# A change to a kernel

A Trainium2 kernel in raw Bass. Each change is traced through the code before it is run; then its result is given, and at the end why.

## The inputs

The reference program's inputs, by name, type and shape:

~~~text
x: float32 [8, 256, 128]
ctx_768: float32 [8, 256, 96]
L0_xattn_W_Q: float32 [128, 128]
L0_xattn_W_K: float32 [96, 128]
L0_xattn_W_V: float32 [96, 128]
L0_xattn_W_O: float32 [128, 128]
L0_xattn_ln_lat_g: float32 [128]
L0_xattn_ln_lat_b: float32 [128]
L0_xattn_ln_in_g: float32 [96]
L0_xattn_ln_in_b: float32 [96]
L0_ffn_W_r: float32 [128, 128]
L0_ffn_W_k: float32 [128, 128]
L0_ffn_W_v: float32 [128, 128]
L0_ffn_mu_r: float32 [128]
L0_ffn_mu_k: float32 [128]
L1_xattn_Wq: float32 [128, 128]
L1_xattn_bq: float32 [128]
L1_xattn_Wk: float32 [96, 128]
L1_xattn_bk: float32 [128]
L1_xattn_Wv: float32 [96, 128]
L1_xattn_bv: float32 [128]
L1_xattn_W1: float32 [128, 256]
L1_xattn_b1: float32 [256]
L1_xattn_W2: float32 [256, 128]
L1_xattn_b2: float32 [128]
L1_ffn_router_w: float32 [8, 128]
L1_ffn_w_gate: float32 [8, 256, 128]
L1_ffn_w_up: float32 [8, 256, 128]
L1_ffn_w_down: float32 [8, 128, 256]
L2_xattn_Wq: float32 [128, 128]
L2_xattn_bq: float32 [128]
L2_xattn_Wk: float32 [96, 128]
L2_xattn_bk: float32 [128]
L2_xattn_Wv: float32 [96, 128]
L2_xattn_bv: float32 [128]
L2_xattn_Wo: float32 [128, 128]
L2_xattn_bo: float32 [128]
L2_ffn_ln_g: float32 [128]
L2_ffn_ln_b: float32 [128]
L2_ffn_rW: float32 [128, 8]
L2_ffn_rb: float32 [8]
L2_ffn_W1: float32 [8, 128, 256]
L2_ffn_b1: float32 [8, 256]
L2_ffn_W2: float32 [8, 256, 128]
L2_ffn_b2: float32 [8, 128]
L3_xattn_ln1_g: float32 [128]
L3_xattn_ln1_b: float32 [128]
L3_xattn_ln2_g: float32 [96]
L3_xattn_ln2_b: float32 [96]
L3_xattn_Wq: float32 [128, 128]
L3_xattn_bq: float32 [128]
L3_xattn_Wk: float32 [96, 128]
L3_xattn_bk: float32 [128]
L3_xattn_Wv: float32 [96, 128]
L3_xattn_bv: float32 [128]
L3_xattn_Wo: float32 [128, 128]
L3_xattn_bo: float32 [128]
L3_ffn_gate_w: float32 [8, 128]
L3_ffn_w1: float32 [8, 128, 128]
L3_ffn_w2: float32 [8, 128, 128]
L3_ffn_w3: float32 [8, 128, 128]
L3_ffn_w1s: float32 [1, 128, 128]
L3_ffn_w2s: float32 [1, 128, 128]
L3_ffn_w3s: float32 [1, 128, 128]
~~~

## The kernel

This version passes the check below. Parts that the changes do not touch are left out, as marked.

~~~python
from contextlib import ExitStack
import math
import concourse.bass as bass
from concourse import mybir
import numpy as np
F32 = mybir.dt.float32
BF16 = mybir.dt.bfloat16
I32 = mybir.dt.int32
ALU = mybir.AluOpType
ACT = mybir.ActivationFunctionType
AX = mybir.AxisListType.X
P = 128
B = 8
T = 256
D = 128
C = 96
NT = B * T // P
EPS = 1e-5
NBLK = 4
BLK = B * T // NBLK
BT = BLK // P
E = 8
HEADS = {"att0": 8, "att1": 16, "att2": 8}
SLOTS = {
    "att0": [(0, 0), (0, 1), (1, 0), (1, 1), (0, 2), (2, 0)],
    "att1": [(0, 0), (0, 1), (1, 0), (1, 1), (0, 2), (2, 0), (1, 2), (2, 1), (2, 2)],
    "att2": [(0, 0), (0, 1), (1, 0), (1, 1), (0, 2), (2, 0)],
}
TWO_ONES = float(np.array([0x3F803F80], np.uint32).view(np.float32)[0])
MAXROW = 96
PACKS = {
    "consts": [("ident", 128), ("index", 8), ("upper", 128), ("iota", 128), ("earlier", 64), ("fulls", 8)],
    "att0": [("wq", 128), ("wk", 128), ("wv", 128), ("xg", 1), ("xb", 1), ("cg", 1), ("cb", 1), ("wo", 128)],
    "ffn0": [("wr", 128), ("wk", 128), ("wv", 128), ("mur", 1), ("muk", 1)],
    "att1": [("wq", 128), ("wk", 128), ("wv", 128), ("bq", 1), ("bk", 1), ("bv", 256),
             ("w1", 256), ("b1", 2), ("w2", 256), ("bo", 128)],
    "moe1": [("router", 8), ("experts", 6144)],
    "att2": [("wq", 128), ("wk", 128), ("wv", 128), ("bq", 1), ("bk", 1), ("bv", 128), ("wo", 128), ("bo", 128)],
    "moe2": [("router", 8), ("rb", 8), ("xg", 1), ("xb", 1), ("w1", 2048), ("b1", 16), ("w2", 2048), ("b2", 128)],
    "att3": [("wq", 128), ("wk", 128), ("wv", 128), ("bq", 1), ("bk", 1), ("bv", 128), ("wo", 128), ("bo", 128),
             ("xg", 1), ("xb", 1), ("cg", 1), ("cb", 1)],
    "moe3": [("router", 8), ("w1", 9 * 128), ("w3", 9 * 128), ("w2", 9 * 128)],
}
STAGES = [s for s in PACKS if s != "consts"]
ATT = ("att0", "att1", "att2")
FLOWS = {"att0": ("att0", "att1"), "att2": ("att2",)}
EARLY = ("att2", 0)
EARLY_BEATS = [(), (), (), (0, 1), (2, 3), (4, 5), (6,), (7,)]
MOE = ("moe1", "moe2", "moe3")
SORTED = ("moe1",)
EXPERT = {"moe1": 768}
PARTS = 2
FIRST_PART = 5
PART = (range(0, 2 * FIRST_PART), range(2 * FIRST_PART, NT))
NORMED = (range(0, 8), range(8, 10), range(10, NT))
CHUNKS = ((0, 1, 2, 3), (4, 5, 6, 7), (8, 9), (10, 11, 12, 13), (14, 15))
FIRST_CHUNK = 3
def part_tiles(g):
    return E + (2 * P * len(PART[g]) - E) // P
PART_AT = (0, part_tiles(0))
TILES = (part_tiles(0), part_tiles(1))
ALL_TILES = sum(TILES)
AHEAD = 6
ALONE = (PART_AT[1] - 1, PART_AT[1])
KEPT = 4
BACK = 16
SORT_STEPS = {"stats": ((-1, 6), (0, 3)), "rstd": ((-1, 7), (0, 4)), "norm": ((-1, 9), (0, 7)), "logits": (0, 12),
              "top": (1, 1), "exp": (1, 1), "first": (1, 2), "second": (1, 3), "mark": (1, 3), "rank": (1, 7),
              "place": (1, 4), "weigh": (1, 5), "load": (2, 6)}
TURN_STEPS = ((-1, 11), (-1, 13), (0, 10))
SEND_STEPS = ((1, 4, range(0, 5)), (2, 4, range(5, 10)))
ZERO_STEPS = range(-14, -2)
ZEROINGS = len(ZERO_STEPS) + 1
SORT_BEATS = {"norm": (-1, 0), "turn": (0, 1), "logits": 2, "top": 3, "exp": 3, "first": (4, 5), "second": (6, 7),
              "mark": 7, "rank": 7, "place": (8, 9, 11), "weigh": 10}
# ... lines 76 to 81 stand in the diff
GROUP = 4
STRIP = P // GROUP
REGIONS = 2
COL_BEAT = {8: 3, 16: 6}
GROUP_LAG = 5
VALUE_BEAT = 4
NORM_BEAT = {8: 4, 16: 7}
PLACE_BEAT = {8: 5, 16: 7}
MIX_BEATS = {"stats": (5, 5), "rstd": (6, 6), "norm": (7, 10), "turn": (3, 5), "turned": (4, 6), "rk": (6, 10), "gate": (7, 11),
             "gated": (5, 6), "mixed": (6, 7)}
CHAIN = ("turn", "finish", "turn_o", "ot", "proj", "hid", "proj2", "residual")
CHAIN_BEATS = {8: (1, 2, 4, 5, 6, None, None, 7), 16: (1, 2, 4, 5, 6, 7, 9, 10)}
H = HEADS
PER_BATCH = {s: (1, 8) for s in ATT}
PER_MIX = {"ffn0": (1, 8)}
ALL_ATT = {s: (1, 8) for s in (*ATT, "att3")}
AT_ONCE = ("moe1", "moe2", "att3", "moe3")
GROUPS = {s: PART if s in SORTED else (range(0, NT - BT), range(NT - BT, NT)) for s in ("moe1", "moe2", "att3", "moe3")}
ROUTE_STEPS = {"moe1": 41, "moe2": 21, "moe3": 17}
NORM_GROUPS = {s: (len(NORMED), 1) if s in SORTED else (2, 1) for s in AT_ONCE}
CHUNKED = {s: (len(CHUNKS), 1) for s in SORTED}
EVENTS = {
    "stats_taken": {**PER_BATCH, **NORM_GROUPS},
    "moments_ready": {**PER_BATCH, **NORM_GROUPS},
    "var_ready": {**PER_BATCH, **NORM_GROUPS},
    "rstd_ready": {**PER_BATCH, **NORM_GROUPS},
    "z_ready": {**PER_BATCH, **{s: (4, 1) for s in AT_ONCE}, **CHUNKED},
    "zt_psum": {**PER_BATCH, **{s: (4, 1) for s in AT_ONCE}, **CHUNKED, "att3": (8, 1)},
    "zt_ready": {**PER_BATCH, **{s: (4, 1) for s in AT_ONCE}, **CHUNKED, "att3": (8, 1)},
    "x_plus": {"moe2": (2, 1)},
    "x_updated": {**ALL_ATT, "moe2": (8, 4), "moe3": (1, 4)},
    "joined": {s: (NT, 1) for s in SORTED},
    "qk_psum": ALL_ATT,
    "v_psum": ALL_ATT,
    "qk_ready": ALL_ATT,
    "v_ready": ALL_ATT,
    "o_ready": ALL_ATT,
    "ot_psum": ALL_ATT,
    "ot_ready": ALL_ATT,
    "proj_psum": ALL_ATT,
    "xb_ready": {s: (1, 8) for s in ("att1", "att2", "att3")},
    "qk0_ready": PER_BATCH, "qkrest_ready": PER_BATCH, "qk1_ready": PER_BATCH, "qk2_ready": PER_BATCH,
    "rows_psum": {s: (H[s], 8) for s in ATT},
    "max_done": {s: (H[s], 8) for s in ATT},
    "max_split": {s: (3, 8) for s in ATT},
    "max_ready": PER_BATCH,
    "maxt_psum": PER_BATCH,
    "maxt_ready": PER_BATCH,
    "cols_psum": {s: (H[s], 8) for s in ATT},
    "exp_ready": {s: (H[s], 8) for s in ATT},
    "av_done": {s: (H[s] // GROUP, 8) for s in ATT},
    "nd_ready": {s: (REGIONS, 8) for s in ATT},
    "nd_psum": PER_BATCH,
    "den_read": PER_BATCH,
    "hid_psum": {"att1": (1, 8)},
    "hid_ready": {"att1": (1, 8)},
    "mix_stats_taken": PER_MIX,
    "mix_moments_ready": PER_MIX,
    "mix_var_ready": PER_MIX,
    "mix_rstd_ready": PER_MIX,
    "mix_z_ready": PER_MIX,
    "mix_zt_psum": PER_MIX,
# ... lines 144 to 160 left out
    "logits_psum": {s: (2, 1) for s in MOE},
    "route_steps": {s: (2 * n, 1) for s, n in ROUTE_STEPS.items()},
    "route_exp_in": {s: (2, 1) for s in MOE},
    "route_exp": {s: (2, 1) for s in MOE},
    "weights_ready": {s: (2, 1) for s in MOE},
    "wt_psum": {s: (4, 1) for s in ("moe2", "moe3")},
    "wt_ready": {s: (4, 1) for s in ("moe2", "moe3")},
    "bias_psum": {"moe2": (4, 1)},
    "bias_added": {"moe2": (4, 1)},
    "up_psum": {"moe1": (ALL_TILES, 1), "moe2": (16, 4), "moe3": (9, 4)},
    "gate_done": {"moe1": (ALL_TILES, 1), "moe3": (9, 4)},
    "h_ready": {"moe1": (ALL_TILES, 1), "moe2": (16, 4), "moe3": (9, 4)},
    "y_psum": {"moe1": (ALL_TILES, 1), "moe2": (8, 4), "moe3": (9, 4)},
    "picked": {s: (PARTS, 1) for s in SORTED},
    "ranks_psum": {s: (PARTS, 1) for s in SORTED},
    "placed_ready": {s: (PARTS, 1) for s in SORTED},
    "experts_ready": {s: (PARTS, 1) for s in SORTED},
    "taken_psum": {s: (ALL_TILES, 1) for s in SORTED},
    "taken_ready": {s: (ALL_TILES, 1) for s in SORTED},
    "ht_psum": {s: (ALL_TILES, 1) for s in SORTED},
    "ht_ready": {s: (ALL_TILES, 1) for s in SORTED},
    "y_ready": {s: (ALL_TILES, 1) for s in SORTED},
    "zs_ready": {"moe3": (8, 4)},
}
class Counts:
    def __init__(self):
        self.base = {}
        for name, stages in EVENTS.items():
            total = 0
            for s in STAGES:
                self.base[name, s] = total
                per, steps = stages.get(s, (0, 0))
                total += per * steps
    def done(self, name, stage, b, k=None):
        if stage == "att1" and isinstance(b, int) and b < 0:
            stage, b = "att0", b + B
        per, steps = EVENTS[name][stage]
        base = self.base[name, stage]
        k = per - 1 if k is None else k
        if isinstance(b, int):
            if b < 0 or (b == 0 and k < 0 and stage != "att1"):
                return base
            if b >= steps:
                return base + per * steps
        return b * per + (base + k + 1)
def build(nc, args, out):
    counts = Counts()
    done = counts.done
    with ExitStack() as ctx:
        def sb(name, shape, dt=F32):
            return ctx.enter_context(nc.sbuf_tensor(name, shape, dt))
        sem = {name: ctx.enter_context(nc.semaphore(name)) for name in EVENTS}
        loaded = {name: ctx.enter_context(nc.semaphore(f"loaded_{name}"))
                  for name in (*PACKS, "x0", "ctx0", "x", "ctx", "ctxt")}
        stack_in = [ctx.enter_context(nc.semaphore(f"stack_in{i}")) for i in range(3)]
        maxrow_in = [ctx.enter_context(nc.semaphore(f"maxrow_in{i}")) for i in range(3)]
        const_ready = ctx.enter_context(nc.semaphore("const_ready"))
        maxrow_ones = ctx.enter_context(nc.semaphore("maxrow_ones"))
        rows_padded = ctx.enter_context(nc.semaphore("rows_padded"))
        values_padded = ctx.enter_context(nc.semaphore("values_padded"))
        wt_out = ctx.enter_context(nc.semaphore("wt_out"))
        scale_in = [ctx.enter_context(nc.semaphore(f"scale_in{i}")) for i in range(2)]
        stored = ctx.enter_context(nc.semaphore("stored"))
        zeros_made = ctx.enter_context(nc.semaphore("zeros_made"))
        zeros_out = ctx.enter_context(nc.semaphore("zeros_out"))
        sent = [ctx.enter_context(nc.semaphore(f"sent{i}")) for i in range(PARTS)]
        taken_in = [ctx.enter_context(nc.semaphore(f"taken_in{i}")) for i in range(AHEAD)]
        y_out = [ctx.enter_context(nc.semaphore(f"y_out{i}")) for i in range(KEPT)]
        back_in = [ctx.enter_context(nc.semaphore(f"back_in{i}")) for i in range(BACK)]
        x_sb = sb("x_sb", [P, NT, D])
        ctx_sb = sb("ctx_sb", [P, NT, C])
        ctxt_sb = sb("ctxt_sb", [C, B * T])
        cols = {s: sum(n for _, n in PACKS[s]) for s in PACKS}
        pack = {s: sb(f"pack_{s}", [P, cols[s]]) for s in PACKS if s not in MOE}
        moe_pack = sb("pack_moe", [P, max(cols[s] for s in MOE)])
        for s in MOE:
            pack[s] = moe_pack
        def par(stage, name, rows=P):
            at = 0
            for n, w in PACKS[stage]:
                if n == name:
                    return pack[stage][0:rows, at:at + w]
                at += w
            raise KeyError(name)
        ident = par("consts", "ident")
        ident16 = sb("ident16", [P, P], BF16)
        upper16 = sb("upper16", [P, P], BF16)
        ones16 = sb("ones16", [P, P], BF16)
        index8 = par("consts", "index")
        stats = sb("stats", [P, NT, 6])
        moments = sb("moments", [P, NT, 2])
        var_eps = sb("var_eps", [P, 2, NT])
        rstd = sb("rstd", [P, 2, NT])
        neghalf = sb("neghalf", [P, 2, NT])
        z = sb("z", [P, NT, D])
        zt = sb("zt", [P, B, 1 + T])
        ct = sb("ct", [C, 2, T])
        qk = sb("qk", [P, 2, T])
        qk_rest = sb("qk_rest", [P, 2, T])
        qk_parts = sb("qk_parts", [P, 6, T], BF16)
        values = {n: sb(f"values{n}", [P, 3, 2, n, STRIP]) for n in (8, 16)}
        stack = [sb(f"stack{i}", [P, 16, 2, T], BF16) for i in range(3)]
        negmax_of = [sb(f"negmax{i}", [P, 2, 16]) for i in range(2)]
        negmax = negmax_of[0]
        negmax_rest = sb("negmax_rest", [P, 2, 16])
        negmax_parts = sb("negmax_parts", [P, 2, 48], BF16)
        maxt = sb("maxt", [48, T], BF16)
        exps = sb("exps", [P, RING, 2 * T])
        nd = sb("nd", [P, REGIONS, T])
        rden = sb("rden", [P, 2, 16])
        o = sb("o", [P, 2, D])
        ot = sb("ot", [P, T])
        hid = sb("hid", [P, 2, T])
        xb = sb("xb", [P, 2, D])
        lg = sb("lg", [P, NT, E])
        rt = [sb(f"rt{i}", [P, NT, E]) for i in range(3)]
        rs = [sb(f"rs{i}", [P, NT]) for i in range(4)]
        weights = sb("weights", [P, NT, E])
        late8 = sb("late8", [P, BACK, P])
        wt = late8[0:E, :, :].rearrange("p n d -> p (n d)")
        back = late8
        gated = sb("gated", [P, 2, BLK])
        ht = sb("ht", [P, 2, 2, BLK])
        late = stack[0][:, :, :, :].rearrange("p h a t -> p (h a t)").bitcast(F32).rearrange("p (n t) -> p n t", t=BLK)
        scale_sb, zs = late[:, 0:2, :], late[:, 2:4, :]
        def flat(tile, at, *shape, bits=32):
            words = tile.rearrange("p h a t -> p (h a t)")[:, 2 * at:]
            n = math.prod(shape)
            words = words[:, 0:2 * n].bitcast(F32) if bits == 32 else words[:, 0:n]
            if len(shape) == 2:
                return words.rearrange("p (a b) -> p a b", a=shape[0])
# ... lines 292 to 297 left out
        placed = sb("placed", [P, 2, NT], I32)
        share = sb("share", [P, 2, NT])
        expert_at = sb("expert_at", [P, ALL_TILES], I32)
# ... lines 301 to 321 left out
        gathered = [nc.dram_tensor(f"gathered_{g}", (TILES[g] * P, D), F32, kind="Internal").ap() for g in range(PARTS)]
        averaged = {(s, g): nc.dram_tensor(f"outputs_{s}_{g}", (TILES[g] * P, D), F32, kind="Internal").ap()
                    for s in SORTED for g in range(PARTS)}
        ps = ctx.enter_context(nc.psum_tensor("ps", [P, 8, 512], F32))
# ... lines 326 to 333 left out
        def max_chain(link):
            return lambda s: [row_beats(s)[-1] + MAX_CHAIN[H[s]]["split turn copy".split().index(link)]]
        def head_number(s, a, u):
            return B * sum(H[t] for t in ATT[:ATT.index(s)]) + a * H[s] + u
# ... lines 338 to 343 left out
        def buf(s, b):
            return (B * ATT.index(s) + b) % 3
# ... lines 346 to 360 left out
        def due(flow, step, u, role, beats):
            tail, total = step[0], B * len(FLOWS[flow])
            lag, at = "pmad".index(role), 0
# ... lines 364 to 376 left out
        def chain(link):
            def beats(s):
                k = CHAIN_BEATS[H[s]][CHAIN.index(link)]
# ... lines 380 to 382 left out
            per = H[s] // GROUP // REGIONS
            return [k + 1 for k in group_beats(s)[per - 1::per]]
        def mix_step(flow, g):
            return [b if flow == "att0" and valid(b) else None for b in (g - 4, g - 5, g - 6)]
        def logits_at(s, tiles):
            if s in SORTED:
                first = GROUPS[s][0 if tiles[0] in GROUPS[s][0] else 1][0]
                return ps[:, SIDE, (tiles[0] - first) * E:(tiles[-1] + 1 - first) * E]
            bank = SIDE if tiles[0] in GROUPS[s][1] else 1 if s == "moe3" else 5
            return ps[:, bank, tiles[0] * E:(tiles[-1] + 1) * E]
        def turn_bank(s, i):
            if s in SORTED:
                return (TURN, TURN, TURN, 5, 6)[i]
            return (0, 1, 0, 6)[i] if s in MOE else (6, SIDE, 6, 6)[i]
        def chunks_of(s):
            return CHUNKS if s in SORTED else tuple(range(4 * i, 4 * i + 4) for i in range(4))
        def last_chunk(s, g):
            return [i for i, chunk in enumerate(chunks_of(s)) if chunk[-1] <= GROUPS[s][g][-1]][-1]
        def qk_bank(s, p):
            return 6 if s == EARLY[0] and p <= 1 else TURN
        def turn_event(s, i):
            return 4 if s == "att3" and i == 3 else i
        def context_event(i):
            return 4 + i if i else 3
        def wt_bank(s, i):
            return (2, 3, SIDE, SIDE)[i] if s == "moe3" else SIDE
        def mix_at(what, heads):
            return MIX_BEATS[what][heads == 16]
        def batch_before(s, b, back):
            n = B * ATT.index(s) + b - back
            return (ATT[n // B], n % B) if n >= 0 else None
        def valid(b):
            return 0 <= b < B
        def wait(eng, name, stage, b, k=None):
            value = done(name, stage, b, k)
            if isinstance(value, int) and value <= 0:
                return
            eng.wait_ge(sem[name], value)
        def before(stage):
            names = [s for s in STAGES if s != "ffn0"]
            return names[names.index(stage) - 1] if names.index(stage) else None
        def after(stage):
            return STAGES[STAGES.index(stage) + 1]
        def wait_x(eng, stage):
            prev = before(stage)
            if prev:
                eng.wait_ge(sem["x_updated"], done("x_updated", prev, 99))
        def uses(s, b):
            return [st for st in ATT for i in range(B)
                    if buf(st, i) == buf(s, b) and (ATT.index(st), i) <= (ATT.index(s), b)]
        def stack_total(s, b):
            return sum(16 * len(SLOTS[st]) for st in uses(s, b))
        def ranks_at(s, g):
            n = len(GROUPS[s][g])
            return ps[:, (0, 5)[g], 0:(n + 1) * E].rearrange("p (n e) -> p n e", e=E)
        def part_of(j):
            return int(j >= PART_AT[1])
        def serial(s, j):
            return SORTED.index(s) * ALL_TILES + j
        def ring(s, j, n):
            return serial(s, j) % n, 16 * (serial(s, j) // n + 1)
        def arrival(s, j):
            head = j if j in ALONE or j % 2 == 0 else j - 1
            same = [k for k in range(head + 1) if (k in ALONE or k % 2 == 0) and k % AHEAD == head % AHEAD]
            return head % AHEAD, 16 * len(same)
        def fetched(s, t, k):
            n = (SORTED.index(s) * NT + t) * 2 + k
            return n % BACK, 16 * (n // BACK + 1)
        def wait_outputs(eng, s, g):
            for j in range(PART_AT[g] + TILES[g] - KEPT, PART_AT[g] + TILES[g]):
                i, landed = ring(s, j, KEPT)
                eng.wait_ge(y_out[i], landed)
        def sort_at(what, tail, u):
            return SORT_STEPS[what] == (tail, u)
        def maxrow_total(s, b):
            return 16 * len(uses(s, b))
        block = ctx.enter_context(nc.Block())
        @block.sync
        def _(sp):
            xin = args["x"].rearrange("(n p) d -> p n d", p=P)
            cin = args["ctx"].rearrange("(n p) d -> p n d", p=P)
            sp.dma_start(x_sb[:, 0:2, :], xin[:, 0:2, :]).then_inc(loaded["x0"], 16)
            sp.dma_start(ctx_sb[:, 0:2, :], cin[:, 0:2, :]).then_inc(loaded["ctx0"], 16)
            for s in ("consts", "att0"):
                sp.dma_start(pack[s][:, :], args[s]).then_inc(loaded[s], 16)
            sp.dma_start(x_sb[:, 2:, :], xin[:, 2:, :]).then_inc(loaded["x"], 16)
            sp.dma_start(ctx_sb[:, 2:, :], cin[:, 2:, :]).then_inc(loaded["ctx"], 16)
            for s in ("ffn0", "att1"):
                sp.dma_start(pack[s][:, :], args[s]).then_inc(loaded[s], 16)
            sp.dma_start(ctxt_sb[:, :], args["ctxt"]).then_inc(loaded["ctxt"], 16)
            for s in ("moe1", "att2", "att3"):
                sp.dma_start(pack[s][:, 0:cols[s]], args[s]).then_inc(loaded[s], 16)
            def load_tile(s, j):
                g, (i, landed) = part_of(j), ring(s, j, AHEAD)
                if j == PART_AT[g]:
                    sp.wait_ge(sent[g], 16 * 2 * len(GROUPS[s][g]) * (SORTED.index(s) + 1))
                n = 1 if j in ALONE else 2
                if j not in ALONE and j % 2:
                    return
                if j + n > AHEAD:
                    wait(sp, "taken_psum", s, 0, j + n - 1 - AHEAD)
                at = (j - PART_AT[g]) * P
                sp.dma_start(taken[:, i:i + n, :], gathered[g][at:at + n * P, :].rearrange("(n p) d -> p n d", p=P))\
                    .then_inc(taken_in[i], 16)
            def clear_rows(n):
                count = ALL_TILES // len(ZERO_STEPS) + 1
                for g in range(PARTS):
                    lo, hi = max(n * count, PART_AT[g]), min((n + 1) * count, PART_AT[g] + TILES[g])
                    if lo < hi:
                        sp.wait_ge(zeros_made, 1)
                        at = slice((lo - PART_AT[g]) * P, (hi - PART_AT[g]) * P)
                        sp.dma_start(gathered[g][at, :].rearrange("(n p) d -> p n d", p=P),
                                     y_kept[:, 0:1, :].to_broadcast([P, hi - lo, P])).then_inc(zeros_out, 16)
            def store_output(s, j):
                i, landed = ring(s, j, KEPT)
                wait(sp, "y_ready", s, 0, j)
                at = (j - PART_AT[part_of(j)]) * P
                sp.dma_start(averaged[s, part_of(j)][at:at + P, :], y_kept[:, i, :])\
                    .then_inc(y_out[i], 16)
            for flow in FLOWS:
                if flow == "att2":
                    for j in range(ALL_TILES + AHEAD):
                        if j < ALL_TILES:
                            load_tile("moe1", j)
                        if j >= AHEAD:
                            store_output("moe1", j - AHEAD)
                for g, heads, (s, p), (sm, m), (sa, a), (sd, d), (sn, n) in steps_of(flow):
                    if valid(p):
                        nh, dh, i = H[s], D // H[s], buf(s, p)
                        if s == "att1" and p < 3:
                            sp.wait_ge(rows_padded, p + 1)
                        if (s, p) == EARLY:
                            wait(sp, "experts_ready", "moe1", 0)
                        wait(sp, "cols_psum", s, p - 3)
                        for j, (qa, kc) in enumerate(SLOTS[s]):
                            if j == 0:
                                wait(sp, "qk0_ready", s, p)
                            if j == 1:
                                wait(sp, "qk1_ready", s, p)
                            if j == 4:
                                wait(sp, "qk2_ready", s, p)
                            n = len(SLOTS[s])
                            sp.dma_start(stack[i][j:j + n * (dh - 1) + 1:n, 0:nh, :, :],
                                         qk_parts[:, qa:3 + kc + 1:3 + kc - qa, :]).then_inc(stack_in[i], 16)
                    if flow == "att0" and g in ZERO_STEPS:
                        clear_rows(g - ZERO_STEPS[0])
                    if (s, p) == EARLY:
                        wait(sp, "y_psum", "moe1", 0)
                        sp.dma_start(pack["moe2"][:, 0:cols["moe2"]], args["moe2"]).then_inc(loaded["moe2"], 16)
                    if valid(m):
                        wait(sp, "maxt_ready", sm, m)
                        wait(sp, "cols_psum", sm, m - 3)
                        i = buf(sm, m)
                        sp.dma_start(stack[i][MAXROW:MAXROW + 3, 0:H[sm], 0, :], maxt[0:3 * H[sm], :])\
                            .then_inc(maxrow_in[i], 16)
            sp.wait_ge(sem["x_updated"], done("x_updated", "moe2", 99))
            sp.dma_start(pack["moe3"][:, 0:cols["moe3"]], args["moe3"]).then_inc(loaded["moe3"], 16)
            def spread(first, last):
                at = slice(first * BLK, (last + 1) * BLK)
                wait(sp, "wt_ready", "moe3", 0, last)
                sp.dma_start(scratch[:, at], wt[:, at]).then_inc(wt_out, 16)
            spread(0, NBLK - 2)
            sp.wait_ge(wt_out, 16)
            def store(blk):
                wait(sp, "x_updated", "moe3", blk)
                sp.dma_start(out.rearrange("(n p) d -> p n d", p=P)[:, blk * BT:(blk + 1) * BT, :],
                             x_sb[:, blk * BT:(blk + 1) * BT, :]).then_inc(stored, 16)
            for blk in range(NBLK):
                if blk == 1:
                    spread(NBLK - 1, NBLK - 1)
                if blk == NBLK - 1:
                    sp.wait_ge(wt_out, 32)
                for e in range(E):
                    n = blk * E + e
                    if n >= 2:
                        wait(sp, "zs_ready", "moe3", (n - 2) // E, (n - 2) % E)
                    src = scratch[e:e + 1, blk * BLK:(blk + 1) * BLK].broadcast_to([P, BLK])
                    sp.dma_start(scale_sb[:, n % 2, :], src).then_inc(scale_in[n % 2], 16)
# ... lines 561 to 563 left out
            sp.wait_ge(stored, 16 * NBLK)
        @block.vector
        def _(dve):
# ... lines 567 to 574 left out
            def take_stats(s, n, context):
                if n < 2 and s == "att0":
                    dve.wait_ge(loaded["x" if n else "x0"], 16)
                    dve.wait_ge(loaded["ctx" if n else "ctx0"], 16)
# ... lines 579 to 606 left out
            def stats_all(s, g, tiles):
                if tiles[-1] == NT - 1:
# ... lines 609 to 632 left out
            def plus_norm(s, g):
                tiles = GROUPS[s][g]
# ... lines 635 to 680 left out
            def beat(flow, step, u):
# ... lines 682 to 698 left out
                if valid(p) and u == 1:
                    wait(dve, "qk_ready", s, p)
                    if total + tail > 0 or flow == "att2":
                        prev_s, prev_b = (s, p - 1) if p else (ATT[ATT.index(s) - 1], B - 1)
# ... lines 703 to 718 left out
                if nxt in SORTED:
# ... lines 720 to 738 left out
                elif tail == 1 and u == 6:
                    stats_all(nxt, 0, GROUPS[nxt][0])
                elif tail == 2 and u == 1:
                    apply_all(nxt, 0, GROUPS[nxt][0])
                if flow == EARLY[0] and 2 <= u < 6 and valid(total + tail + 2) and total + tail + 2 >= FETCHED_EARLY:
# ... lines 744 to 791 left out
            def single_head():
                s = "att3"
                dve.wait_ge(loaded[s], 16)
                stats_all(s, 1, GROUPS[s][1])
                apply_all(s, 1, GROUPS[s][1])
                for step in range(B + 2):
# ... lines 798 to 803 left out
                    if step >= 3 and 2 * (step - 3) in GROUPS["moe3"][0]:
# ... lines 805 to 809 left out
                    if step == B:
                        moments_all("moe3", 0, GROUPS["moe3"][0])
# ... lines 812 to 833 left out
                    if step == B:
                        apply_all("moe3", 0, GROUPS["moe3"][0])
# ... lines 836 to 838 left out
            def router_of(s, g):
                ts = slice(GROUPS[s][g][0], GROUPS[s][g][-1] + 1)
                n = len(GROUPS[s][g])
# ... lines 842 to 850 left out
            def route_logits(s, g):
                chain, over, idx, lgg, rtg, rsg, wg = router_of(s, g)
                lp = logits_at(s, GROUPS[s][g]).rearrange("p (n e) -> p n e", e=E)
                wait(dve, "logits_psum", s, 0, g)
                if s == "moe2":
                    rb = par(s, "rb").unsqueeze(1).to_broadcast([P, len(GROUPS[s][g]), E])
# ... lines 857 to 879 left out
            def route_weights(s, g):
# ... lines 881 to 892 left out
                assert s in SORTED or steps_taken[s] == (g + 1) * ROUTE_STEPS[s]
                assert s in SORTED or all(steps_taken[t] == 2 * ROUTE_STEPS[t] for t in SORTED), steps_taken
                wait(dve, "weights_ready", s, 0, g)
            def mark_picks(s, g):
# ... lines 897 to 899 left out
                n = len(GROUPS[s][g])
# ... lines 901 to 903 left out
            def place_tokens(s, g, part):
                chain, over, idx, e_all, rtg, rsg, wg = router_of(s, g)
                tiles, at = GROUPS[s][g], lists_of(s)
# ... lines 907 to 939 left out
            def join_outputs(s, t):
                for k in range(2):
                    n, landed = fetched(s, t, k)
                    dve.wait_ge(back_in[n], landed)
# ... lines 944 to 948 left out
            def beside_tile(s, j):
                at = SORT_BEATS
                if j in at["norm"]:
                    apply_all(s, len(NORMED) - 1, CHUNKS[FIRST_CHUNK + at["norm"].index(j)])
                if j == at["top"]:
                    route_logits(s, 1)
                if j in at["first"]:
                    route_pick(s, 1, (0,), at["first"].index(j))
                if j in at["second"]:
                    route_pick(s, 1, (1,), at["second"].index(j))
# ... lines 959 to 962 left out
                if j in at["place"]:
                    place_tokens(s, 1, at["place"].index(j))
                if j in JOIN_TILES:
                    join_outputs(s, JOIN_TILES.index(j))
                if j in EARLY_TILES:
                    beside_last_tiles(EARLY_TILES.index(j))
# ... lines 969 to 977 left out
            def sorted_tiles(s):
                for j in range(-2, ALL_TILES + 1):
                    if 0 <= j + 1 < ALL_TILES:
# ... lines 981 to 985 left out
                    if 0 <= j - 1:
                        i, landed = ring(s, j - 1, KEPT)
                        dve.wait_ge(sem["y_psum"], done("y_psum", s, 0, j - 1))
                        if landed > 16:
                            dve.wait_ge(y_out[i], landed - 16)
# ... lines 991 to 1025 left out
            def block_of(s, blk, first=False, final=False):
                for e in range(E):
# ... lines 1028 to 1037 left out
                    if final and s == "moe2" and e == 1:
                        stats_all("att3", 0, GROUPS["att3"][0])
                    if final and s == "moe2" and e == 3:
                        apply_all("att3", 0, GROUPS["att3"][0])
            def experts(s):
                dve.wait_ge(loaded[s], 16)
                if s in SORTED:
# ... lines 1045 to 1050 left out
                stats_all(s, 1, GROUPS[s][1])
                apply_all(s, 1, GROUPS[s][1])
# ... lines 1053 to 1091 left out
        def _(pool):
# ... lines 1093 to 1153 left out
            def attention(flow):
                first = FLOWS[flow][0]
                nxt = after(FLOWS[flow][-1])
                make_rstd(first, 0, first == "att0") if (first, 0) != EARLY else None
                pad_values() if first == "att0" else None
                total = B * len(FLOWS[flow])
                for tail, heads, (s, p), (sm, m), (sa, a), (sd, d), (sn, n) in steps_of(flow):
                    f, f1, f2 = mix_step(flow, tail + total)
                    if valid(d) and d == 0:
                        pool.wait_ge(loaded[sd], 16)
                    for u in range(heads):
                        if u == 0 and valid(n):
                            make_rstd(sn, n, sn == "att0")
                        if u == mix_at("rstd", heads) and f is not None:
                            wait(pool, "mix_moments_ready", "ffn0", f)
                            wait(pool, "mix_z_ready", "ffn0", f - 1)
                            pool.tensor_scalar(mix_var[:, :], mix_moments[:, :, 1], 1.0, EPS, ALU.mult, ALU.add)\
                                .then_inc(sem["mix_var_ready"], 1)
                            wait(pool, "mix_var_ready", "ffn0", f)
                            pool.tensor_tensor(mix_rstd[:, :], mix_var[:, :], neghalf[:, 0, 0:2], ALU.pow)\
                                .then_inc(sem["mix_rstd_ready"], 1)
                        if u == 1 and valid(p):
                            wait(pool, "qk0_ready", s, p)
                            pool.tensor_tensor(qk_rest[:, :, :], qk[:, :, :], qk_parts[:, 0:6:3, :], ALU.subtract)\
                                .then_inc(sem["qkrest_ready"], 1)
                        if u == 2 and valid(p):
                            wait(pool, "qkrest_ready", s, p)
                            pool.tensor_copy(qk_parts[:, 1:6:3, :], qk_rest[:, :, :]).then_inc(sem["qk1_ready"], 1)
                            wait(pool, "qk1_ready", s, p)
                            pool.tensor_tensor(qk_parts[:, 2:6:3, :], qk_rest[:, :, :], qk_parts[:, 1:6:3, :],
                                               ALU.subtract).then_inc(sem["qk2_ready"], 1)
                        if u == 3 and valid(d) and sd != "att0":
                            add_bias(sd, d)
                        for i in range(len(NORMED) - 1) if nxt in SORTED else ():
                            if (tail, u) == SORT_STEPS["rstd"][i]:
                                make_rstd_all(nxt, i, NORMED[i])
                        for at_tail, at_beat, tiles in SEND_STEPS if nxt in SORTED else ():
                            if (tail, u) == (at_tail, at_beat):
                                send_rows(nxt, 0, tiles)
                        b = total + tail + 3
                        if flow == EARLY[0] and u in (3, 7) and valid(b) and b >= FETCHED_EARLY:
                            for k in range(2):
                                fetch_output("moe1", 2 * b + u // 4, k)
                        if u == 5 and valid(p) and s == "att1" and p < 3:
                            wait(pool, "cols_psum", s, p - 3)
                            pool.memset(stack[buf(s, p)][0:MAXROW, 0:8, 1, :].bitcast(F32), 0.0).then_inc(rows_padded, 1)
                        for st, b, _ in due(flow, (tail, heads), u, "m", max_chain("split")):
                            split_max(st, b)
                        if u == mix_at("mixed", heads) and f2 is not None:
                            wait(pool, "gated", "ffn0", f2)
                            xs = x_sb[:, 2 * f2:2 * f2 + 2, :]
                            pool.tensor_tensor(xs, xs, gv.rearrange("p (t c) -> p t c", t=2), ALU.add)\
                                .then_inc(sem["mixed"], 1)
                    if tail == 1 and nxt not in SORTED:
                        make_rstd_all(nxt, 0, GROUPS[nxt][0])
                    if f1 is not None:
                        wait(pool, "gate_ready", "ffn0", f1)
                        wait(pool, "val_psum", "ffn0", f1 - 1)
                        pool.tensor_tensor(kact, krelu, krelu, ALU.mult).then_inc(sem["kact_ready"], 1)
            def send_rows(s, g, tiles):
                if tiles[0] == GROUPS[s][g][0]:
                    pool.wait_ge(zeros_out, 16 * ZEROINGS) if s == SORTED[0] and g == 0 else None
# ... lines 1216 to 1221 stand in the diff
                g = int(t in GROUPS[s][1])
                if t == GROUPS[s][g][0] and k == 0:
                    wait_outputs(pool, s, g)
                n, landed = fetched(s, t, k)
# ... lines 1226 to 1231 stand in the diff
                make_rstd_all(s, len(NORMED) - 1, NORMED[-1])
                send_rows(s, 1, GROUPS[s][1])
                for t in range(2 * FETCHED_EARLY):
                    for k in range(2):
                        fetch_output(s, t, k)
                    if t == 5:
                        make_rstd(EARLY[0], 0, False)
            for s in STAGES:
                if s in FLOWS:
                    attention(s)
                if s in ("ffn0", *ATT):
                    continue
                pool.wait_ge(loaded[s], 16)
                if s in SORTED:
                    sorted_tiles(s)
                    continue
                if s == "att3":
                    make_rstd_all(s, 0, GROUPS[s][0])
                make_rstd_all(s, 1, GROUPS[s][1])
                if s == "att3":
                    for d in range(B):
                        if d == B - 2:
                            make_rstd_all("moe3", 0, GROUPS["moe3"][0])
                        add_bias(s, d)
        @block.scalar
        def _(act):
            act.wait_ge(const_ready, 1)
            def copy_turned(s, p):
                wait(act, "zt_psum", s, p)
                wait(act, "qk_psum", s, p - 1)
                dst = zt[:, 0, 1:1 + T]
                if s == "att0":
                    wait(act, "v_psum", s, p - 1)
                    nc.scalar.activation(dst, ps[:, TURN, 0:T], ACT.Identity, bias=par(s, "xb"), scale=par(s, "xg"))
                    last = nc.scalar.activation(ct[:, 0, :], ps[0:C, TURN, T:2 * T], ACT.Identity, bias=par(s, "cb", C),
                                                scale=par(s, "cg", C))
                else:
                    last = nc.scalar.activation(dst, ps[:, qk_bank(s, p), 0:T], ACT.Copy)
                last.then_inc(sem["zt_ready"], 1)
            def copy_all(s, chunks=range(4)):
                if chunks[0] == 0:
                    act.wait_ge(loaded[s], 16)
                for i in chunks:
                    wait(act, "zt_psum", s, 0, turn_event(s, i))
                    wait(act, "qk_psum", before(s), 99) if s in MOE else None
                    chunk = chunks_of(s)[i]
                    dst = zt[:, chunk[0] // 2:chunk[-1] // 2 + 1, 1:1 + T]
                    src = ps[:, turn_bank(s, i), 0:len(chunk) * P].rearrange("p (b t) -> p b t", t=T)
                    if s in ("moe2", "att3"):
                        last = nc.scalar.activation(dst, src, ACT.Identity, bias=par(s, "xb"), scale=par(s, "xg"))
                    else:
                        last = nc.scalar.activation(dst, src, ACT.Copy)
                    last.then_inc(sem["zt_ready"], 1)
            def fill_stacks(i):
                rows = stack[i][64:MAXROW, 8:16, :, :].rearrange("p h a t -> p (h a t)").bitcast(F32)
                nc.scalar.activation(rows, zt[64:MAXROW, 0, 0:1].to_broadcast([MAXROW - 64, 8 * T]), ACT.Copy)
                fill_ones(i)
            def fill_ones(i):
                ones = stack[i][MAXROW:MAXROW + 3, :, 1, :].bitcast(F32)
                half = neghalf[MAXROW:MAXROW + 3, 0, 0:1].unsqueeze(2).to_broadcast([3, 16, T // 2])
                nc.scalar.activation(ones, half, ACT.Copy, scale=-2.0 * TWO_ONES).then_inc(maxrow_ones, 1)
            def beat(flow, step, u):
# ... lines 1294 to 1296 left out
                if nxt in SORTED:
                    if (tail, u) in TURN_STEPS:
                        copy_all(nxt, [TURN_STEPS.index((tail, u))])
# ... lines 1300 to 1377 left out
            def copy_max(s, m):
                wait(act, "maxt_psum", s, m)
                if (s, m) != ("att0", 0):
                    prev_s, prev_b = (s, m - 1) if m else (ATT[ATT.index(s) - 1], B - 1)
# ... lines 1382 to 1385 left out
            def route_exp(s, g):
                ts = slice(GROUPS[s][g][0], GROUPS[s][g][-1] + 1)
# ... lines 1388 to 1458 left out
            def sorted_tiles(s):
                for j in range(-2, ALL_TILES):
                    if 0 <= j + 2 < ALL_TILES:
                        act.wait_ge(sem["taken_psum"], done("taken_psum", s, 0, j + 2))
                        act.wait_ge(sem["up_psum"], done("up_psum", s, 0, j)) if j >= 0 else None
                        nc.scalar.activation(taken_t[:, j % 2, :], ps[:, 2, 0:P], ACT.Copy).then_inc(sem["taken_ready"], 1)
                    if 0 <= j + 1 < ALL_TILES:
# ... lines 1466 to 1473 left out
                    if j in SORT_BEATS["turn"]:
                        copy_all(s, [FIRST_CHUNK + SORT_BEATS["turn"].index(j)])
                    if j == SORT_BEATS["exp"]:
                        route_exp(s, 1)
                    if j in EARLY_TILES:
                        beside_last_tiles(EARLY_TILES.index(j))
# ... lines 1480 to 1506 left out
            for s in STAGES:
# ... lines 1508 to 1514 left out
                elif s in SORTED:
# ... lines 1516 to 1519 left out
        def _(pe):
# ... lines 1521 to 1529 left out
            def turn_all(s, chunks=range(4)):
                for i in chunks:
                    wait(pe, "z_ready", s, 0, i)
                    if i == 2 and s not in SORTED:
                        wait(pe, "zt_ready", s, 0, 0)
                    if s in SORTED and 0 < i < FIRST_CHUNK:
# ... lines 1536 to 1539 left out
            def logits(s, g):
                pe.wait_ge(loaded[s], 16)
                wait(pe, "zt_ready", s, 0, last_chunk(s, g))
                for t in GROUPS[s][g]:
# ... lines 1544 to 1633 left out
            def turn_averages(s, d):
                wait(pe, "nd_ready", s, d)
                wait(pe, "x_updated", s, d - 1) if d or before(s) not in SORTED else None
# ... lines 1637 to 1641 left out
            def beat(flow, step, u):
# ... lines 1643 to 1724 left out
                if nxt in SORTED:
                    if (tail, u) in TURN_STEPS:
                        wait(pe, "qk_ready", FLOWS[flow][-1], 99)
                        wait(pe, "hid_ready", FLOWS[flow][-1], B - 5 + (tail == 0))
                        turn_all(nxt, [TURN_STEPS.index((tail, u))])
# ... lines 1730 to 1845 left out
            def rank_tokens(s, g):
                n = len(GROUPS[s][g])
# ... lines 1848 to 1862 left out
            def sorted_tiles(s):
                for j in range(-2, ALL_TILES + 2):
                    if 0 <= j + 2 < ALL_TILES:
                        i = ring(s, j + 2, AHEAD)[0]
                        head, landed = arrival(s, j + 2)
                        pe.wait_ge(taken_in[head], landed)
                        pe.wait_ge(sem["taken_ready"], done("taken_ready", s, 0, j + 1)) if j >= -1 else None
                        pe.transpose(ps[:, 2, 0:P], taken[:, i, :], ident).then_inc(sem["taken_psum"], 1)
                    if 0 <= j + 1 < ALL_TILES:
# ... lines 1872 to 1878 left out
                    if 0 <= j < ALL_TILES:
# ... lines 1880 to 1884 left out
                    if 0 <= j - 1 < ALL_TILES:
# ... lines 1886 to 1892 left out
                    if j in SORT_BEATS["turn"]:
                        turn_all(s, [FIRST_CHUNK + SORT_BEATS["turn"].index(j)])
# ... lines 1895 to 1898 left out
                    if j in EARLY_TILES:
                        beside_last_tiles(EARLY_TILES.index(j))
# ... lines 1901 to 1956 left out
            for s in STAGES:
# ... lines 1958 to 1960 left out
                if before(s) in SORTED:
# ... lines 1962 to 1968 left out
                elif s in SORTED:
# ... lines 1970 to 1972 left out
def columns(inputs):
# ... lines 1974 to 1995 left out
    got["consts"] = {"ident": np.eye(P, dtype=np.float32), "index": row(np.arange(E, dtype=np.float32) - E),
# ... lines 1997 to 2029 left out
        at = 0
# ... lines 2031 to 2036 left out
def kernel(**inputs):
# ... lines 2038 to 2040 left out
    ctx = np.asarray(inputs["ctx_768"]).reshape(B * T, C)
    arrays = {"x": x.reshape(B * T, D), "ctx": ctx, "ctxt": ctx.T, **columns(inputs)}
# ... lines 2043 to 2050 left out
~~~

## The check

Each version is built for the chip and then run in the instruction-level simulator with its race detector on. The run must end, and the outputs must be finite and agree with the reference within bounds. A version can fail by a data race, a semaphore race, a deadlock, NaN or inf, wrong values, a read of memory that it has not written, or a refusal by the build. The simulator fills memory that was never written with NaN and refuses most reads of bytes that still belong to an earlier tile.

## Change 1, to the kernel above

~~~diff
--- before.py
+++ after.py
@@ -76,6 +76,9 @@
 EARLY_TILES = (34, 35, 37, 38, 40, 41, 43, 45)
 JOIN_TILES = (32, 33, 35, 36, 38, 39, 41, 42)
 FETCHED_EARLY = 4
+IN_FLIGHT = 2
+SEND_TILE = 13
+FETCH_TILE = 31
 ROW_BEATS = {8: [1, 2, 3, 4, 4, 5, 5, 6], 16: [1 + u for u in range(16)]}
 MAX_CHAIN = {8: (0, 2, 2), 16: (0, 3, 3)}
 RING = 8
@@ -1216,6 +1219,11 @@
                     wait(pool, "placed_ready", s, 0, g)
                 for t in tiles:
                     for k in range(2):
+                        n = 2 * (t - GROUPS[s][g][0]) + k
+                        if n >= IN_FLIGHT:
+                            pool.wait_ge(sent[g], 16 * (n - IN_FLIGHT + 1))
+                        if g == 1:
+                            wait(pool, "taken_psum", s, 0, SEND_TILE + n)
                         at = bass.IndirectOffsetOnAxis(ap=placed[:, k, t:t + 1], axis=0)
                         pool.indirect_dma_start(gathered[g], at, z[:, t, :], None).then_inc(sent[g], 16)
             def fetch_output(s, t, k):
@@ -1226,6 +1234,12 @@
                 if landed > 16:
                     at = 2 * (t - BACK // 2) + k
                     wait(pool, "joined", s, 0, at // 2)
+                at = 2 * t + k - IN_FLIGHT
+                if at >= 0:
+                    m, arrived = fetched(s, at // 2, at % 2)
+                    pool.wait_ge(back_in[m], arrived)
+                if t < 2 * FETCHED_EARLY:
+                    wait(pool, "taken_psum", s, 0, min(FETCH_TILE + 2 * t + k, ALL_TILES - 1))
                 at = bass.IndirectOffsetOnAxis(ap=placed[:, k, t:t + 1], axis=0)
                 pool.indirect_dma_start(back[:, n, :], None, averaged[s, g], at).then_inc(back_in[n], 16)
             def sorted_tiles(s):
~~~

### Trace

1. Hunks in order.
 - Constants: `IN_FLIGHT = 2`, `SEND_TILE = 13`, `FETCH_TILE = 31`. No memory is touched.
 - `send_rows`: before each indirect DMA, a Pool wait on `sent[g]` for `n >= 2`, and for `g == 1` a wait on `taken_psum` of tile `SEND_TILE + n`.
 - `fetch_output`: a Pool wait on the `back_in` slot of the fetch two places earlier, and for `t < 8` a wait on `taken_psum` of tile `min(31 + 2t + k, 45)`.
 - No buffer, bank, operand or DMA is added; only waits on the Pool queue.

2. Constants by hand. `part_tiles(0)` is 8 + (2560 - 8)//128 = 27 and `part_tiles(1)` is 8 + (1536 - 8)//128 = 19. So `ALL_TILES` is 46, `PART_AT` is (0, 27) and `ALONE` is (26, 27). The names are module constants defined before `build`. The waits are `wait_ge` on the issuing engine, so no operand rule is involved. `t`, `k` and `n` are Python integers, and the `n` assigned in `send_rows` is local. Closed.

3. `sent[0]` trips. The loop makes 20 DMAs for part 0, each `.then_inc(sent[g], 16)`. `SEND_STEPS` calls it with tiles 0-4 and then 5-9; `n = 2 * (t - GROUPS[s][g][0]) + k` continues across the calls, 0 to 19.
 - n = 0 and n = 1: no `sent` wait; both are issued.
 - n = 2: `pool.wait_ge(sent[g], 16 * (n - IN_FLIGHT + 1))` is `sent[0] >= 16`, with DMAs 0 and 1 issued and 32 the possible total.
 - n = 10 (t = 5, k = 0): `sent[0] >= 144`, with 160 issued.
 - n = 19: `sent[0] >= 288`, with 304 issued.
 The value never exceeds what earlier DMAs give, so this wait alone cannot hang.

4. Does `sent[0] >= 16` at n = 2 say that DMA 0 has landed? DMAs 0 and 1 are both in flight and both increment `sent[0]`. Nothing in the printed lines makes DMA 1 wait for DMA 0. The Trainium skill's DMA page states that two DMAs through one engine or queue are not ordered in completion, and that when two in flight share a semaphore, the lower wait can be met by the later one's increments; it asks for one semaphore per in-flight slot. The wait can therefore be met by DMA 0's 16, by DMA 1's 16, or by a mixture. The same holds at each later n: one of the issued DMAs may be outstanding, and which one is not fixed.

5. Is any data consumer harmed by this? The reader is SP: `sp.wait_ge(sent[g], 16 * 2 * len(GROUPS[s][g]) * (SORTED.index(s) + 1))`, which is 320 for part 0 and 192 for part 1, the full totals. So gathered rows are read only after every send has landed. No data race or wrong value follows; what is left is the wait itself, which different increments can meet. That is a semaphore race by the check's own terms.

6. Do the kernel's other DMA waits have the same form? `zeros_out` is waited at `16 * ZEROINGS`, the total for 12 clearing steps plus one split at part 27: count is 46//12 + 1 = 4, so 12 steps cover 48, and step 6 covers tiles 24-27, which crosses the boundary and makes two DMAs; 13 in all agrees. `taken_in`, `y_out` and `back_in` are rings with one semaphore per slot. `wt_out >= 16` is taken before the second `spread` is issued. The printed DMA waits checked here are full totals or single-slot counts; the new `sent` wait is neither.

7. `sent[1]`: 12 DMAs, n = 0 to 11. The same partial wait occurs, again after two are issued. The added wait is `taken_psum` of tiles 13 to 24. Can it hang, since SP's `load_tile` of tile 27 waits for `sent[1] >= 192`? Tile 24 is loaded with 25 after `taken_psum` of 25 - 6 = 19, before SP meets tile 27. SP has by then stored up to tile 20, so with `KEPT` = 4 DVE can write outputs through 24. PE transposes tile 24 at its j = 22, which needs `taken_ready` of 23. Nothing printed there needs tile 27, so this wait can be met.

8. `fetch_output`'s ring wait. For t = 1, k = 0, `at` is 0: `fetched(s, 0, 0)` gives slot 0, value 16. For t = 8, k = 0, `at` is 14: slot 14, value 16. Slot 14's next DMA is t = 15, k = 0, issued later. Each slot has one DMA in flight at its wait, so these waits are unambiguous. The later fetches made inside `attention` use the same rule. Closed by `n % BACK, 16 * (n // BACK + 1)`.

9. Fetch pacing. t = 0 waits for tile 31 and 32, t = 5 for tiles 41 and 42, t = 7 for 45 and 45. DVE joins tile 7 at `JOIN_TILES[7]` = 42, so it then depends on `taken_psum` 45, issued by PE at j = 43. ACT makes `taken_ready` 44 at its j = 42 after `up_psum` 42. Whether PE can finish j = 42 without something DVE does after the join turns on left-out lines; the tightness is noted and left open.

10. A second point in the same Pool loop: `if t == 5: make_rstd(EARLY[0], 0, False)` now stands behind `taken_psum` 42, which PE issues at j = 40. `beside_last_tiles` starts at tile 34, and `EARLY_BEATS` gives beats (0, 1) at its index 3, tile 38. If a left-out line on DVE or PE needs this `rstd_ready`, or what comes from it, by tile 38, then PE never reaches j = 40 and the engines hang. The body of `beside_last_tiles` is not printed, so this is a possible deadlock and not an established one.

11. Weighing. The partial `sent` wait is met first in program order: at n = 2 of part 0, during the last steps of the attention flow, before any tile of `moe1` is loaded. It exists on every schedule, since DMAs 0 and 1 are issued with no wait on `sent` between them. The deadlock of steps 9 and 10 lies later and rests on unseen lines. No data race follows, since SP waits for the totals. The forecast is a semaphore race on `sent[0]`; the main doubt is whether the detector takes one Pool queue's DMAs as ordered in completion, which the Trainium skill denies.

Verdict before the run: it fails with a semaphore race (chance of passing: 10 in 100).

### Result

The version failed with a semaphore race.

~~~text
SemaphoreRace: Pool (I-4224) waits for semaphore $213 sent0 >= 16, which can be met by Pool (I-4218) (incremented it to 16) and also by Pool (I-4221) (incremented it to 32): on hardware the wait may pass after either.
~~~

## Trying a fix

Steps 3 and 4 found this: at n = 2, `sent0 >= 16` (I-4224) can be met by send I-4218 or I-4221. Waiting for whole pairs removes the choice. Step 10's early `make_rstd` likely also waits too late, so it moves to t = 2.

~~~diff
--- before.py
+++ after.py
@@ -1221,6 +1221,6 @@
                     for k in range(2):
                         n = 2 * (t - GROUPS[s][g][0]) + k
-                        if n >= IN_FLIGHT:
-                            pool.wait_ge(sent[g], 16 * (n - IN_FLIGHT + 1))
+                        if n and n % IN_FLIGHT == 0:
+                            pool.wait_ge(sent[g], 16 * n)
                         if g == 1:
                             wait(pool, "taken_psum", s, 0, SEND_TILE + n)
@@ -1249,5 +1249,5 @@
                     for k in range(2):
                         fetch_output(s, t, k)
-                    if t == 5:
+                    if t == 2:
                         make_rstd(EARLY[0], 0, False)
             for s in STAGES:
~~~

At each even n from 2, all n sends issued so far are required, so no partial count remains and at most two are in flight. No semaphore is added. After t = 2, `make_rstd` stands behind `taken_psum` 36, which PE issues at j = 34, rather than 42. The main risk is where the left-out `beside_last_tiles` takes its statistics: later than the join at tile 36 would hang. The tight last fetches of step 9 are a smaller risk. Chance of passing: 77 in 100.

The patched version passed the check.

The pass confirms that whole-pair waits cure the race on `sent[0]`; `sent[1]` goes through the same lines. They order slightly more than a bound of two needs: an even-numbered send waits for both sends before it, so the rolling overlap is given up. Moving `make_rstd` to t = 2 was a guess at left-out lines and was not run alone, so its need is unproven. The patched version was not run on a chip.

## Why change 1 failed

The deciding rule comes from the message and from the Trainium skill's DMA page: DMAs on one queue are not ordered in completion, so a count below the issued total does not say which has landed, unless the uncounted DMAs are ordered after the wait or after the DMAs that it counts. Here DMA 1 is issued before the wait and does not wait for DMA 0. In the printed lines before the change only SP waited on `sent`, for full totals, which leave no such choice. On a chip the rows would still be right, since SP keeps those waits; the bound on sends in flight fails.

The trace in hindsight. Steps 3 and 4 decided it. Step 4 is false in "one of the issued DMAs may be outstanding": a mixture can meet the wait with both of the first two unfinished, since the 16 may be split between them, as the step's own "mixture" allows. The hangs of steps 9 and 10 rest on left-out lines. The patched version keeps the `FETCH_TILE` waits and passes, so the tightness of step 9 does not hang it; whether `make_rstd` behind t = 5 would have hung, as step 10 suspects, stays open, because the patch moved it.

To carry over. When a throttle is added to a stream of DMAs that share one completion semaphore, check whether more than one can be in flight at each wait. If an uncounted one is ordered neither after the wait nor after the counted ones, either wait for the whole total issued so far, or give each slot in flight its own semaphore.
